# A change to a kernel

A Trainium2 kernel in raw Bass. Each change is traced through the code before it is run; then its result is given, and at the end why.

## The inputs

From the reference program:

~~~python
kernel_name = 'mk_decoder_preln_d1_seqx_r2_27ced6'
~~~

The reference program's inputs, by name, type and shape:

~~~text
x: float32 [4, 1024, 1024]
ctx_1024: float32 [4, 1024, 512]
L0_attn_Wq: float32 [1024, 1024]
L0_attn_Wk: float32 [1024, 1024]
L0_attn_Wv: float32 [1024, 1024]
L0_attn_Wo: float32 [1024, 1024]
L0_xattn_Wq: float32 [128, 512]
L0_xattn_bq: float32 [128]
L0_xattn_Wk: float32 [128, 512]
L0_xattn_bk: float32 [128]
L0_ffn_gate_weight: float32 [64, 1024]
L0_ffn_gate_up_proj: float32 [64, 768, 1024]
L0_ffn_down_proj: float32 [64, 1024, 384]
L0_ffn_similarity: float32 [64, 64]
~~~

## The kernel

This version passes the check below. Parts that the changes do not touch are left out, as marked.

~~~python
from contextlib import ExitStack
import numpy as np
import concourse.bass as bass
from concourse import mybir
F32 = mybir.dt.float32
F32R = mybir.dt.float32r
BF16 = mybir.dt.bfloat16
I32 = mybir.dt.int32
U32 = mybir.dt.uint32
ALU = mybir.AluOpType
ACT = mybir.ActivationFunctionType
AX = mybir.AxisListType
P = 128
B, S, H = 4, 1024, 1024
NH, HD = 16, 64
HB = H // P
TB = S // P
NP = NH // 2
# ... lines 19 to 22 left out
BANK = 512
GQ = BANK // P
EPS = 1e-5
MASKED = -1e30
START = 1
LOADED = 16
SUP = 4
PAD = SUP * P
class Memory:
    def __init__(self, nc, scope):
        self.nc, self.scope, self.sems = nc, scope, []
    def sb(self, name, shape, dt=F32):
        return self.scope.enter_context(self.nc.sbuf_tensor(name, shape, dt))
    def ps(self, name, shape, dt=F32):
        return self.scope.enter_context(self.nc.psum_tensor(name, shape, dt))
    def sem(self, name):
        self.sems.append(self.dma_sem(name))
        return self.sems[-1]
    def dma_sem(self, name):
        return self.scope.enter_context(self.nc.semaphore(name))
    def start_counts(self):
        with self.nc.Block() as block:
            @block.gpsimd
            def _(pool):
                for sem in self.sems:
                    pool.sem_inc(sem, START)
def raw(ap):
    return ap.bitcast(F32)
def stand_alone(eng, passed):
    eng.sem_inc(passed, 1)
def constants(nc, m):
    ident = m.sb("ident", [P, P])
    ident16 = m.sb("ident16", [P, P], BF16)
    mask16 = m.sb("mask16", [P, P], BF16)
    half = m.sb("minus_half", [P, TB])
    made = m.sem("const_made")
    passed = m.sem("passed")
    with nc.Block() as block:
        @block.gpsimd
        def _(pool):
            pool.memset(ident[:, :], 0.0).then_inc(made, 1)
            pool.memset(ident16[:, :], 0.0).then_inc(made, 1)
            pool.memset(mask16[:, :], 0.0).then_inc(made, 1)
            pool.memset(half[:, :], -0.5).then_inc(made, 1)
            pool.wait_ge(made, 4)
            for t in (ident, ident16):
                pool.affine_select(out=t[:, :], in_=t[:, :], compare_op=ALU.not_equal, fill=1.0,
                                   base=0, pattern=[[-1, P]], channel_multiplier=1).then_inc(made, 1)
            pool.affine_select(out=mask16[:, :], in_=mask16[:, :], compare_op=ALU.is_ge, fill=MASKED,
                               base=0, pattern=[[-1, P]], channel_multiplier=1).then_inc(made, 1)
            pool.wait_ge(made, 7)
    return ident, ident16, mask16, half, passed
def self_attention(nc, const, x, wqkv, cos, sin, attn_out):
    ident, ident16, mask16, half_power, passed = const
    HALF = S // 2
    UNITS = [(h, g) for h in range(2) for g in range(S // BANK)]
    NU = len(UNITS)
    KB = [GQ * (g + 1) for _, g in UNITS]
    STEPS = [(u, kb) for u in range(NU) for kb in range(KB[u])]
    NS = len(STEPS)
# ... lines 83 to 98 stand in the diff
    TILES = NP * (NS + 2) + 2 * TB
    def steps_from(u):
        return sum(KB[:u])
    def at_border(p):
        return p % NP >= NP - 2
    def chains_in(p):
# ... lines 105 to 110 stand in the diff
        u, kb = STEPS[s]
        if KB[u] == GQ:
            then = [(u + 1, kb + 1)] if kb + 1 < GQ else []
        else:
            then = [(u + 1, kb // 2)] if kb % 2 == 0 else [(u + 2, 0)] if kb == KB[u] - 1 else []
        return [(unit // NU, unit % NU, i) for unit, i in then if unit < NU or not last]
    def extra_tiles(p, s, more, last):
        tiles = []
# ... lines 119 to 122 left out
        if more and p in X_AT:
# ... lines 124 to 126 left out
    def tile_order(p, more, last):
        order = []
        for s in range(NS):
            order.append(("probs", s))
            order += extra_tiles(p, s, more, last)
        return {key: i for i, key in enumerate(order)}
    def first_tile(b, p, more):
        return b * TILES + (1 + p * (NS + 2) + TB * (more and p == NP - 1))
    with ExitStack() as scope:
        m = Memory(nc, scope)
        stats = m.sb("ln1_stats", [P, TB, 2, 6])
        mean_var = m.sb("ln1_mean_var", [P, TB, 2])
# ... lines 139 to 145 stand in the diff
        cos_sb = m.sb("cos_sb", [P, S])
# ... lines 147 to 154 stand in the diff
        inv_sum = m.sb("inv_sum", [P, NQ])
        probs = [m.sb(f"probs{g}", [P, GQ, BANK * (g + 1)]) for g in range(S // BANK)]
        first_load = m.sb("first_load", [2, 1])
# ... lines 158 to 160 left out
        out_t = m.sb("out_t", [P, 2, BANK])
        ps_s = m.ps("ps_s", [P, 2, 2 * BANK])
        ps_t = m.ps("ps_t", [P, 2, BANK])
# ... lines 164 to 177 stand in the diff
        o_half, o_ok, o_out = m.sem("o_half"), m.sem("o_ok"), [m.dma_sem(f"o_out{i}") for i in range(2)]
        PAIRS = B * NP
        def exists(j):
            return not isinstance(j, int) or j < PAIRS
# ... lines 182 to 195 left out
        def _(sp):
            def load_w(j, p, i, wait=True):
                if wait:
# ... lines 199 to 212 stand in the diff
                sp.wait_ge(rope_ok, START + j * 4 + n)
                for a in range(4):
                    sp.dma_start(turned[32 * a:32 * a + 32, :], proj[32 * (a ^ 1):32 * (a ^ 1) + 32, c % 2, :]).then_inc(turn_in, 16)
            for t in range(XS):
                sp.dma_start(x_tile[:, t, :], x[0, t * P:(t + 1) * P, :]).then_inc(x_in[t], 16)
# ... lines 218 to 221 left out
            for t in range(XS, TB):
                sp.wait_ge(xt_ok, START + t - XS + 1)
                sp.dma_start(x_tile[:, t - XS, :], x[0, t * P:(t + 1) * P, :]).then_inc(x_in[t - XS], 16)
# ... lines 225 to 227 left out
            turn_halves(0, 3, 2)
            load_w(1, 1, 0)
            load_w(1, 1, 1)
            turn_halves(0, 4, 3)
            for i in range(RAWS, NC):
                load_w(1, 1, i)
            def attention(b, p, more, last, first=False):
# ... lines 235 to 274 stand in the diff
                sp.wait_ge(w_in[k], START + 16 * LOADS * PAIRS)
        @block.gpsimd
        def _(pool):
            for i in range(2):
                pool.dma_start(first_load[i:i + 1, :], cos[0:1, 0:1]).then_inc(o_out[i], LOADED)
            def rest_of_w(j, i):
                pool.wait_ge(w_hi_ok, START + j * NC + i + 1)
                a = slice(KH * (i % 2), KH * (i % 2) + KH)
                pool.tensor_tensor(w_lo[:, i // 2, a, :], w_raw[:, i % RAWS, :, :], raw(w_hi[:, i // 2, a, :]), ALU.subtract).then_inc(w_lo_ok, 1)
            def find_rstd(b, t):
                pool.wait_ge(ln_step, START + (b * TB + t) * 3 + 3)
                stand_alone(pool, passed)
                pool.tensor_scalar(rstd[:, t:t + 1], mean_var[:, t, 1:2], EPS, 1.0, ALU.add, ALU.mult).then_inc(ln_eps, 1)
                pool.wait_ge(ln_eps, START + b * TB + t + 1)
                pool.tensor_tensor(rstd[:, t:t + 1], rstd[:, t:t + 1], half_power[:, 0:1], ALU.pow).then_inc(ln_rstd, 1)
            def ln1(b, t):
# ... lines 291 to 297 stand in the diff
                pool.wait_ge(o_ok, START + (b * NP + p) * NU + u + 1)
                pool.dma_start(attn_out[b, p, h * HD:(h + 1) * HD, g * BANK:(g + 1) * BANK],
                               out_t[h * HD:(h + 1) * HD, u % 2, :]).then_inc(o_out[u % 2], 16)
            def prologue():
                for t in range(TB):
                    if t < NC:
                        rest_of_w(0, t)
                    find_rstd(0, t)
                for i in range(4):
                    rest_of_w(1, i)
            def attention(b, p, more, last, first=False):
# ... lines 309 to 343 stand in the diff
            for i in range(2):
                pool.wait_ge(o_out[i], LOADED + 16 * PAIRS * NU // 2)
        @block.tensor
        def _(pe):
# ... lines 348 to 354 left out
            def project(j, p, c, steps, out):
                kind, half = chains_of(p)[c]
                a = slice(half * HALF, half * HALF + HALF)
                for n in steps:
                    k, term = divmod(n, 3)
                    if half == 0 and term == 0 and k % KH == 0:
                        pe.wait_ge(w_lo_ok, START + j * NC + kind * 2 + k // KH + 1)
                    xs, ws = ((xt_hi, w_hi), (xt_hi, w_lo), (xt_lo, w_hi))[term]
                    mm = pe.matmul(out[:, :], ws[:, kind, k, :], xs[:, k, a], start=(n == 0), stop=(n == 3 * HB - 1))
                if steps[-1] == 3 * HB - 1:
                    mm.then_inc(qkv_ok, 1)
            def scores(j, slot, u, i):
                h, g = UNITS[u]
# ... lines 368 to 386 stand in the diff
                for c in range(NC):
                    if c == 0:
                        pe.wait_ge(xt_lo_ok, START + GQ)
                    elif c == 3:
                        pe.wait_ge(xt_lo_ok, START + TB)
                    if c >= 2:
                        pe.wait_ge(qkv_read, START + c - 1)
                    stand_alone(pe, passed)
                    project(0, 0, c, range(3 * HB), ps_o if c % 2 else ps_qkv)
                    if c < 2:
                        turn_x(GQ + c)
                    elif c == 2:
# ... lines 399 to 412 left out
            def weigh_values(j, slot, s, tile):
                u, kb = STEPS[s]
# ... lines 415 to 423 left out
            def attention(b, p, more, last, first=False):
                j, slot = b * NP + p, p % 2
                tiles, base = tile_order(p, more, last), first_tile(b, p, more)
                for s, (u, kb) in enumerate(STEPS):
# ... lines 428 to 431 left out
                    at = tiles["probs", s]
                    pe.wait_ge(tile_lo_ok, START + (base + (at - 1)))
# ... lines 434 to 445 left out
                    for kind, a, e in extra_tiles(p, s, more, last):
                        at = tiles[kind, a, e]
                        pe.wait_ge(tile_lo_ok, START + (base + (at - 1)))
                        if kind == "v":
                            n = chains_of(p + a).index((V, e))
                            pe.wait_ge(qkv_read, START + (j + a) * NC + n + 1)
                            for r in range(GQ):
                                mm = pe.transpose(ps_t[:, (1 + at) % 2, r * P:(r + 1) * P], proj[:, n % 2, r * P:(r + 1) * P], ident[:, :])
                        else:
                            if e == 0:
# ... lines 456 to 469 stand in the diff
            def drain():
                weigh_values(PAIRS - 1, 1, NS - 1, first_tile(B - 1, NP - 1, False) + NS + 1)
            for_pairs(pe, prologue, attention, drain)
        @block.scalar
        def _(act):
            def split_w(j, p, i):
                act.wait_ge(w_in[i % RAWS], START + 16 * (j * LOADS + i // RAWS + 1))
                if i % 2 == 0 and p > 0:
                    act.wait_ge(qkv_ok, START + (j - 1) * NC + chains_of(p - 1).index((i // 2, 1)) + 1)
                a = slice(KH * (i % 2), KH * (i % 2) + KH)
                act.activation(w_hi[:, i // 2, a, :], w_raw[:, i % RAWS, :, :], ACT.Copy).then_inc(w_hi_ok, 1)
            def split_x(t):
                act.wait_ge(xt_ok, START + t + 1)
                act.activation(xt_hi[:, :, t * P:(t + 1) * P],
                               ps_s[:, t % 2, :].rearrange("p (k c) -> p k c", c=P), ACT.Copy).then_inc(xt_hi_ok, 1)
            def empty_bank(j, p, c, bank):
# ... lines 486 to 503 stand in the diff
                               ps_t[:, place, :].rearrange("p (t h d) -> p t h d", t=GQ, d=HD), ACT.Copy).then_inc(tile_hi_ok, 1)
            def split_next_x(b, p, t, part, tile, place):
                act.wait_ge(tile_ok, START + (tile + 1))
                if part == 0 and t % GQ == 0:
                    act.wait_ge(qkv_ok, START + (b * NP + NP - 1) * NC + (3 if t == 0 else NC))
                act.activation(xt_hi[:, GQ * part:GQ * part + GQ, t * P:(t + 1) * P],
                               ps_t[:, place, :].rearrange("p (k c) -> p k c", c=P), ACT.Copy).then_inc(tile_hi_ok, 1)
# ... lines 511 to 517 left out
            def normalise(j, u, i):
                h, g = UNITS[u]
                n = GQ * u + i
                keys = P * (GQ * g + i + 1)
                act.wait_ge(inv_ok, START + j * NQ + n + 1)
                act.activation(probs[g][:, i, 0:keys], probs[g][:, i, 0:keys], ACT.Copy, scale=inv_sum[:, n:n + 1]).then_inc(norm_ok, 1)
            def lo_summand(j, u):
# ... lines 525 to 527 left out
                act.activation(out_t[(1 - h) * HD:(2 - h) * HD, u % 2, :], ps_o[HD:P, :], ACT.Copy).then_inc(o_half, 1)
            def prologue():
# ... lines 530 to 552 left out
                normalise(0, 0, 3)
                exps(0, 1, 0)
                for i in range(4):
                    split_w(1, 1, i)
                normalise(0, 1, 0)
# ... lines 558 to 569 stand in the diff
                    elif not first:
                        act.wait_ge(pv_ok, START + j * NS - 1)
                    off = P * max(0, kb - GQ * g)
                    act.activation(pt_hi[:, s % 2, off:], ps_t[:, (1 + at) % 2, off:], ACT.Copy).then_inc(tile_hi_ok, 1)
                    for args in fresh:
                        normalise(*args)
                    fresh = []
                    if kb == 0 and u > 0:
                        lo_summand(j, u - 1)
                    elif s == 0 and not first:
                        lo_summand(j - 1, NU - 1)
                    for kind, a, e in extra_tiles(p, s, more, last):
                        at = tiles[kind, a, e]
                        if kind == "v":
# ... lines 584 to 597 stand in the diff
                lo_summand(PAIRS - 1, NU - 1)
            for_pairs(act, prologue, attention, drain)
        @block.vector
        def _(dve):
            def moments(b, t, tile, loaded, count):
                dve.wait_ge(loaded, count)
                for c in range(2):
                    dve.bn_stats(stats[:, t, c, :], tile[:, c * BANK:(c + 1) * BANK]).then_inc(ln_step, 1)
                dve.wait_ge(ln_step, START + (b * TB + t) * 3 + 2)
                stand_alone(dve, passed)
                dve.bn_aggr(mean_var[:, t, :], stats[:, t, :, :].rearrange("p a s -> p (a s)")).then_inc(ln_step, 1)
# ... lines 609 to 615 stand in the diff
                                  ALU.subtract, ALU.mult).then_inc(xn_ok, 1)
            def rest_of_x(t):
                dve.wait_ge(xt_hi_ok, START + t + 1)
# ... lines 619 to 646 stand in the diff
                dve.tensor_tensor(v[slot][:, a, :, 1, :], ps_t[:, place, :].rearrange("p (t h d) -> p t h d", t=GQ, d=HD),
                                  raw(v[slot][:, a, :, 0, :]), ALU.subtract).then_inc(tile_lo_ok, 1)
            def rest_of_next_x(t, part, tile, place):
                dve.wait_ge(tile_hi_ok, START + (tile + 1))
                a = slice(GQ * part, GQ * part + GQ)
                dve.tensor_tensor(xt_lo[:, a, t * P:(t + 1) * P], ps_t[:, place, :].rearrange("p (k c) -> p k c", c=P),
                                  raw(xt_hi[:, a, t * P:(t + 1) * P]), ALU.subtract).then_inc(tile_lo_ok, 1)
# ... lines 654 to 664 left out
            def add_parts(j, u):
                h, g = UNITS[u]
                dve.wait_ge(o_half, START + j * NU + u + 1)
# ... lines 668 to 673 stand in the diff
                        first_moments(t + 1)
                    ln1(t)
                    if t >= 1:
# ... lines 677 to 707 stand in the diff
                    for args in fresh:
                        invert(*args)
                    fresh = []
                    at = tiles["probs", s]
                    dve.wait_ge(tile_hi_ok, START + (base + (at + 1)))
                    off = P * max(0, kb - GQ * g)
                    dve.tensor_tensor(pt_lo[:, s % 2, off:], ps_t[:, (1 + at) % 2, off:], raw(pt_hi[:, s % 2, off:]),
                                      ALU.subtract).then_inc(tile_lo_ok, 1)
# ... lines 716 to 720 left out
                    elif s == 0 and not first:
                        add_parts(j - 1, NU - 1)
                    for kind, a, e in extra_tiles(p, s, more, last):
                        at = tiles[kind, a, e]
                        if kind == "v":
# ... lines 726 to 735 stand in the diff
                add_parts(PAIRS - 1, NU - 1)
            for_pairs(dve, prologue, attention, drain)
def mix_features(nc, const, logits, x, attn_out, wo, ctx_t, xw, xbias, gate, rows, out):
    ident, ident16, mask16, half, passed = const
    HALVES = H // BANK
# ... lines 741 to 745 left out
    with ExitStack() as scope:
# ... lines 747 to 768 left out
        mean_var = m.sb("mix_mean_var", [P, 2, 2])
        rstd = m.sb("mix_rstd", [P, 2])
# ... lines 771 to 775 left out
        zero_ok, zero_out = m.sem("zero_ok"), m.sem("zero_out")
        w_in = [m.sem(f"mix_w_in{i}") for i in range(4)]
        small_in = m.sem("mix_small_in")
        w_hi_ok, w_lo_ok = m.sem("mix_w_hi"), m.sem("mix_w_lo")
# ... lines 780 to 803 left out
        def _(sp):
# ... lines 805 to 826 left out
            def store_x3(g):
                row = PAD + g * P
                sp.wait_ge(ln_ok, START + nth_norm(3, g) + 1)
                sp.dma_start(rows[row:row + P, 0:H], work[:, 1, :]).then_inc(x3_out, 16)
# ... lines 831 to 881 left out
        def _(pool):
# ... lines 883 to 890 left out
        def _(pe):
# ... lines 892 to 895 left out
            def project_ctx(b, n):
                pe.wait_ge(ctx_lo, START + b * QUARTERS + 2 * n + 2)
                for w in range(2):
# ... lines 899 to 901 left out
                    for q in range(2):
                        hi, lo = ctx_sb[2 * n + q]
# ... lines 904 to 1015 left out
        def _(act):
# ... lines 1017 to 1030 left out
            def split_qk(b, n):
                for w in range(2):
                    act.wait_ge(proj_ok, START + (b * 2 + n) * 2 + w + 1)
                    act.activation(qk[:, 2 * w, n * BANK:(n + 1) * BANK], ps_r[:, w, :], ACT.Identity,
                                   bias=bias[:, w:w + 1]).then_inc(proj_hi, 1)
# ... lines 1036 to 1109 left out
        def _(dve):
            for k in range(HB + 1):
                dve.wait_ge(w_hi_ok, START + k + 1)
                dst, hi = (wo_lo[:, k - 1, :], wo_hi[:, k - 1, :]) if k else (t[:, :, :].rearrange("p c d -> p (c d)") for t in (xw_lo, xw_hi))
                dve.tensor_tensor(dst, raw_weights(k), raw(hi), ALU.subtract).then_inc(w_lo_ok, 1)
            dve.wait_ge(small_in, START + 32)
            def rest_of_ctx(b, q):
                dve.wait_ge(ctx_hi, START + b * QUARTERS + q + 1)
                hi, lo = ctx_sb[q]
                dve.tensor_tensor(lo, raw_ctx(q), raw(hi), ALU.subtract).then_inc(ctx_lo, 1)
            def rest_of_qk(b, n):
                for w in range(2):
                    dve.wait_ge(proj_hi, START + (b * 2 + n) * 2 + w + 1)
                    a = slice(n * BANK, (n + 1) * BANK)
                    dve.scalar_tensor_tensor(out=qk[:, 2 * w + 1, a], in0=ps_r[:, w, :], scalar=bias[:, w:w + 1],
                                             in1=raw(qk[:, 2 * w, a]), op0=ALU.add, op1=ALU.subtract).then_inc(proj_lo, 1)
# ... lines 1126 to 1145 left out
            def normalise(which, g):
                s = which - 2
                b, i = divmod(g, TB)
                dve.wait_ge(ln_rstd, START + nth_norm(which, g) + 1)
                if which == 2 and i == 0:
                    dve.wait_ge(r_ok, START + g)
                elif which == 2 and i == 1:
                    dve.wait_ge(et_ok, START + b * TB + TB - 1)
                elif which == 2:
                    dve.wait_ge(t2_ok, START + g)
                elif i == 0:
                    dve.wait_ge(et_ok, START + b * TB + TB)
                else:
                    dve.wait_ge(t3_ok, START + g)
                    dve.wait_ge(x3_out, START + g * 16)
                dst = first_x2 if which == 2 and i == 0 else work[:, s, :]
                dve.tensor_scalar(dst, res[:, g % 2, :], mean_var[:, s, 0:1], rstd[:, s:s + 1],
                                  ALU.subtract, ALU.mult).then_inc(ln_ok, 1)
# ... lines 1164 to 1222 left out
def route(nc, const, logits, lo16, hi16, starts, similarity, rows):
    ident, passed = const[0], const[-1]
# ... lines 1225 to 1227 left out
    with ExitStack() as scope:
# ... lines 1229 to 1271 left out
        def _(pool):
# ... lines 1273 to 1421 left out
def experts(nc, const, logits, lo16, hi16, starts, w_gu, w_down, rows, out):
    ident, passed = const[0], const[-1]
    N = B * TB
    W = 2 * P
    HALF = HB * W // 2
# ... lines 1427 to 1430 left out
    with ExitStack() as scope:
# ... lines 1432 to 1507 left out
        def _(sp):
# ... lines 1509 to 1534 left out
        def _(pool):
# ... lines 1536 to 1600 left out
        def _(pe):
# ... lines 1602 to 1720 left out
        def _(act):
# ... lines 1722 to 1814 left out
        def _(dve):
# ... lines 1816 to 1824 left out
            def start_list(n):
                dve.wait_ge(list_ps, START + n)
                hi = hi16[:, bass.ds(n, 1), :].rearrange("p a n -> p (a n)").unsqueeze(2)
# ... lines 1828 to 1844 left out
            def finish_list(n):
# ... lines 1846 to 1851 left out
                at = tails_before(dve, n) + n * SUP
# ... lines 1853 to 1897 left out
            def rest_of(e, c):
                for q in range(2):
# ... lines 1900 to 1902 left out
                    dve.tensor_tensor(gu_lo[:, c // 2, b], raw_w[:, c % RING, a], raw(gu_hi[:, c // 2, b]), ALU.subtract).then_inc(lo_ok, 1)
# ... lines 1904 to 1906 left out
            def super_block(e, t0, t1):
# ... lines 1908 to 1911 left out
                def rest_of_h(f):
                    dve.wait_ge(hs_hi_ok, START + e * FB + f + 1)
                    dve.tensor_tensor(hs_lo[:, f, :], act_s[:, :], raw(hs_hi[:, f, :]), ALU.subtract).then_inc(hs_lo_ok, 1)
# ... lines 1915 to 1955 left out
            def tail_block(e, t):
# ... lines 1957 to 1959 left out
                def rest_of_h(f):
                    dve.wait_ge(th_hi_ok, START + t * FB + f + 1)
                    dve.tensor_tensor(ht_lo[:, f, :], ps_h[:, f * P:(f + 1) * P], raw(ht_hi[:, f, :]), ALU.subtract).then_inc(th_lo_ok, 1)
# ... lines 1963 to 1980 left out
def rope_tables():
    inv = 1.0 / 10000.0 ** (np.arange(0, HD, 2, dtype=np.float32) / HD)
    freqs = np.einsum("i,j->ij", np.arange(S, dtype=np.float32), inv)
    emb = np.concatenate((freqs, freqs), axis=-1)
    c, s = np.cos(emb).astype(np.float32), np.sin(emb).astype(np.float32)
    s[:, :HD // 2] *= -1
# ... lines 1987 to 1993 stand in the diff
        "x": i["x"],
        "wqkv": tidy(qkv.transpose(4, 0, 1, 3, 2, 5)),
        "cos": cos, "sin": sin,
        "wo": tidy(i["L0_attn_Wo"].T),
        "ctx_t": tidy(i["ctx_1024"].transpose(0, 2, 1)),
        "xw": tidy(np.concatenate([i["L0_xattn_Wq"].T, i["L0_xattn_Wk"].T], 1)),
# ... lines 2000 to 2005 left out
def build(nc, x, wqkv, cos, sin, wo, ctx_t, xw, xbias, gate, similarity, w_gu, w_down, out):
    attn_out = nc.dram_tensor("attn_out", (B, NP, P, S), F32, kind="Internal").ap()
    rows = nc.dram_tensor("rows", (PAD + B * S, H + E), F32, kind="Internal").ap()
# ... lines 2009 to 2019 left out
def kernel(**inputs):
# ... lines 2021 to 2024 left out
    args = {n: nc.dram_tensor(n, a.shape, mybir.dt.from_np(a.dtype), kind="ExternalInput").ap() for n, a in arrays.items()}
# ... lines 2026 to 2029 left out
~~~

## The check

Each version is built for the chip and then run in the instruction-level simulator with its race detector on. The run must end, and the outputs must be finite and agree with the reference within bounds. A version can fail by a data race, a semaphore race, a deadlock, NaN or inf, wrong values, a read of memory that it has not written, or a refusal by the build. The simulator fills memory that was never written with NaN and refuses most reads of bytes that still belong to an earlier tile. The race detector takes semaphore waits and drains, with what follows from them, as order. Queue order serves between TensorE's matmuls and transposes, except in the row-tile case below; on another engine it does not order a compute instruction's write after an earlier compute instruction's read, whatever the distance. It also counts as data races, when nothing orders them, two engines on one PSUM bank and 32-partition quadrant, reads included; two matmuls from different row tiles of one tiling mode into one bank and quadrant; and two Pool instructions in which different Q7 cores both read or both write the same 16 partitions, the cores being counted from each operand's start partition. A wait on an engine's compute instruction covers its earlier compute instructions. Most reads of SBUF or PSUM bytes last written under another tensor's name are refused, padding included.

## Change 1, to the kernel above

~~~diff
--- before.py
+++ after.py
@@ -83,16 +83,21 @@
     NQ = GQ * NU
     NC = 6
     PER = NS // NC
-    Q, K, V = range(3)
+    K, Q, V = range(3)
     KH = HB // 2
-    STEADY = [(Q, 0), (K, 0), (Q, 1), (K, 1), (V, 0), (V, 1)]
-    BORDER = [(Q, 0), (K, 0), (V, 0), (Q, 1), (K, 1), (V, 1)]
-    ROPE_AT = {False: (5, 9, 15, 17), True: (5, 9, 17, 21)}
+    STEADY = [(K, 0), (Q, 0), (K, 1), (Q, 1), (V, 0), (V, 1)]
+    BORDER = [(K, 0), (Q, 0), (V, 0), (K, 1), (Q, 1), (V, 1)]
+    SCALED_AT = {False: (5, 9, 15, 18), True: (5, 9, 17, 21)}
+    ADDED_AT = {False: (6, 10, 16, 19), True: (6, 10, 18, 21)}
+    HI_AT = {False: (6, 10, 16, 20), True: (6, 10, 18, 21)}
+    LO_AT = {False: (7, 11, 17, 21), True: (7, 11, 19, 22)}
+    TWIN_AT = {False: {15: 1, 22: 3}, True: {15: 1, 22: 3}}
     V0_AT = {False: 21, True: 15}
-    V1_AT = 5
-    W_AT = {3: (1, 4), 5: (1, 5), 17: (2, 0), 19: (2, 1), 21: (2, 2), 23: (2, 3)}
-    X_AT = {6: ((13, 14), (16, 17), (19, 20), (22, 23)), 7: ((2, 3), (4, 6), (8, 9), (10, 11))}
-    MOMENTS_AT = {6: {10: 0, 13: 1, 17: 2, 20: 3, 23: 4}, 7: {2: 5, 6: 6, 8: 7}}
+    V1_AT = 3
+    W_AT = {4: (1, 4), 5: (1, 5), 18: (2, 0), 19: (2, 1), 22: (2, 2), 23: (2, 3)}
+    XN = GQ
+    X_AT = {6: ((13, 14), (16, 17), (18, 19), (20, 22)), 7: ((2, 3), (4, 5), (6, 7), (8, 9))}
+    MOMENTS_AT = {6: {4: 0, 6: 1, 8: 2, 10: 3, 16: 4, 20: 5, 23: 6}, 7: {3: 7}}
     RAWS = 2
     LOADS = NC // RAWS
     XS = GQ
@@ -105,6 +110,8 @@
         return BORDER if at_border(p) else STEADY
     def chains_of(p):
         return chains_in((p - 1) % NP)
+    def turns_of(p):
+        return turns_in((p - 1) % NP)
     def turns_in(p):
         return [i for i, (kind, half) in enumerate(chains_in(p)) if kind != V]
     def next_queries(s, last):
@@ -139,7 +146,7 @@
         rstd = m.sb("ln1_rstd", [P, TB])
         xt_hi = m.sb("xt_hi", [P, HB, S], F32R)
         xt_lo = m.sb("xt_lo", [P, HB, S], F32R)
-        x_next = m.sb("x_next", [P, 2, H])
+        x_next = m.sb("x_next", [P, XN, H])
         w_raw = m.sb("w_raw", [P, RAWS, KH, P])
         w_hi = m.sb("w_hi", [P, 3, HB, P], F32R)
         w_lo = m.sb("w_lo", [P, 3, HB, P], F32R)
@@ -147,8 +154,9 @@
         sin_sb = m.sb("sin_sb", [P, S])
         proj = m.sb("proj", [P, 2, HALF])
         turned = m.sb("turned", [P, HALF])
-        qk_hi = [m.sb(f"qk_hi{i}", [P, 4, S], F32R) for i in range(2)]
-        q_lo = [m.sb(f"q_lo{i}", [P, S], F32R) for i in range(2)]
+        q_hi = m.sb("q_hi", [P, 2, S], F32R)
+        q_lo = m.sb("q_lo", [P, 2, S], F32R)
+        k_hi_lo = [m.sb(f"k_hi_lo{i}", [P, 2, S], F32R) for i in range(2)]
         v = [m.sb(f"v{i}", [P, TB, 2, 2, HD], F32R) for i in range(2)]
         neg_max = m.sb("neg_max", [P, NQ])
         row_sum = m.sb("row_sum", [P, NQ])
@@ -164,14 +172,13 @@
         ps_o = m.ps("ps_o", [P, BANK])
         ps_qkv = m.ps("ps_qkv", [P, BANK])
         x_in = [m.sem(f"x_in{i}") for i in range(XS)]
-        next_in = [m.sem(f"next_in{i}") for i in range(2)]
         w_in = [m.sem(f"w_in{i}") for i in range(RAWS)]
         tab_in, turn_in = m.sem("tab_in"), m.sem("turn_in")
         ln_step, ln_eps, ln_rstd = m.sem("ln_step"), m.sem("ln_eps"), m.sem("ln_rstd")
         xn_ok, xt_ok, xt_hi_ok, xt_lo_ok = (m.sem(n) for n in ("xn_ok", "xt_ok", "xt_hi_ok", "xt_lo_ok"))
         w_hi_ok, w_lo_ok = m.sem("w_hi_ok"), m.sem("w_lo_ok")
         qkv_ok, qkv_read = m.sem("qkv_ok"), m.sem("qkv_read")
-        rope_step, rope_ok, qk_hi_ok, qk_lo_ok = (m.sem(n) for n in ("rope_step", "rope_ok", "qk_hi_ok", "qk_lo_ok"))
+        rope_step, rope_ok, qk_hi_ok, qk_lo_ok, twin_ok = (m.sem(n) for n in ("rope_step", "rope_ok", "qk_hi_ok", "qk_lo_ok", "twin_ok"))
         tile_ok, tile_hi_ok, tile_lo_ok = m.sem("tile_ok"), m.sem("tile_hi_ok"), m.sem("tile_lo_ok")
         s_ok, max_ok, exp_ok = m.sem("s_ok"), m.sem("max_ok"), m.sem("exp_ok")
         inv_ok, norm_ok, pv_ok = m.sem("inv_ok"), m.sem("norm_ok"), m.sem("pv_ok")
@@ -199,14 +206,11 @@
                     sp.wait_ge(w_lo_ok, START + (j * NC + (i - RAWS + 1)))
                 sp.dma_start(w_raw[:, i % RAWS, :, :], wqkv[p % NP, i // 2, i % 2, :, :, :]).then_inc(w_in[i % RAWS], 16)
             def load_next(b, t):
-                if t < 2:
-                    turned_x = first_tile(b, NP - 2, True)
-                elif t - 2 < GQ:
-                    turned_x = first_tile(b, NP - 2, True) + (tile_order(NP - 2, True, False)["x", t - 2, 1] + 1)
-                else:
-                    turned_x = first_tile(b, NP - 1, True) + (tile_order(NP - 1, True, False)["x", t - 2, 1] + 1)
+                turned_x = first_tile(b, NP - 2, True)
+                if t >= XN:
+                    turned_x = turned_x + (tile_order(NP - 2, True, False)["x", t - XN, 1] + 1)
                 sp.wait_ge(tile_ok, START + turned_x)
-                sp.dma_start(x_next[:, t % 2, :], x[b + 1, t * P:(t + 1) * P, :]).then_inc(next_in[t % 2], 16)
+                sp.dma_start(x_next[:, t % XN, :], x[b + 1, t * P:(t + 1) * P, :]).then_inc(x_in[t % XN], 16)
             def turn_halves(j, c, n):
                 sp.wait_ge(qkv_read, START + j * NC + c + 1)
                 stand_alone(sp, passed)
@@ -235,40 +239,34 @@
                 j = b * NP + p
                 c = turns_in(p)
                 if more and p == NP - 2:
-                    load_next(b, 0)
-                    load_next(b, 1)
+                    for t in range(XN):
+                        load_next(b, t)
+                if exists(j + 1):
+                    turn_halves(j + 1, c[0], 0)
                 if exists(j + 2):
                     load_w(j + 2, p + 2, 0)
-                if exists(j + 1):
-                    turn_halves(j + 1, c[0], 0)
-                if more and p == NP - 1:
-                    load_next(b, 6)
-                if exists(j + 2):
                     load_w(j + 2, p + 2, 1)
-                if more and p == NP - 1:
-                    load_next(b, 7)
                 if exists(j + 1):
                     turn_halves(j + 1, c[1], 1)
-                    turn_halves(j + 1, c[2], 2)
+                    if not at_border(p):
+                        turn_halves(j + 1, c[2], 2)
                 if more and p == NP - 2:
-                    load_next(b, 2)
-                if exists(j + 1) and not at_border(p):
-                    turn_halves(j + 1, c[3], 3)
+                    load_next(b, 4)
+                if exists(j + 1):
+                    turn_halves(j + 1, c[2 if at_border(p) else 3], 2 if at_border(p) else 3)
+                if more and p == NP - 2:
+                    load_next(b, 5)
                 if exists(j + 2):
                     load_w(j + 2, p + 2, 2)
-                if more and p == NP - 2:
-                    load_next(b, 3)
                 if exists(j + 1) and at_border(p):
                     turn_halves(j + 1, c[3], 3)
                 if exists(j + 2):
                     load_w(j + 2, p + 2, 3)
                 if more and p == NP - 2:
-                    load_next(b, 4)
+                    load_next(b, 6)
+                    load_next(b, 7)
                 if exists(j + 2):
                     load_w(j + 2, p + 2, 4)
-                if more and p == NP - 2:
-                    load_next(b, 5)
-                if exists(j + 2):
                     load_w(j + 2, p + 2, 5)
             for_pairs(sp, lambda: None, attention, lambda: None)
             for k in range(RAWS):
@@ -291,7 +289,7 @@
                 find_rstd(b, t)
                 pool.wait_ge(ln_rstd, START + b * TB + t + 1)
                 stand_alone(pool, passed)
-                pool.tensor_scalar(x_next[:, t % 2, :], x_next[:, t % 2, :], mean_var[:, t, 0:1], rstd[:, t:t + 1],
+                pool.tensor_scalar(x_next[:, t % XN, :], x_next[:, t % XN, :], mean_var[:, t, 0:1], rstd[:, t:t + 1],
                                    ALU.subtract, ALU.mult).then_inc(xn_ok, 1)
             def store(b, p, u):
                 h, g = UNITS[u]
@@ -309,35 +307,33 @@
                 j = b * NP + p
                 if not first:
                     store(b if p else b - 1, (p - 1) % NP, NU - 1)
-                if more and p == NP - 1:
-                    ln1(b + 1, 5)
                 if exists(j + 1):
                     rest_of_w(j + 1, 4)
-                store(b, p, 0)
+                if more and p == NP - 2:
+                    ln1(b + 1, 0)
                 if exists(j + 1):
                     rest_of_w(j + 1, 5)
+                store(b, p, 0)
                 if more and p == NP - 1:
-                    ln1(b + 1, 6)
                     ln1(b + 1, 7)
                 if more and p == NP - 2:
-                    ln1(b + 1, 0)
+                    ln1(b + 1, 1)
+                    ln1(b + 1, 2)
+                    ln1(b + 1, 3)
                 store(b, p, 1)
+                store(b, p, 2)
                 if more and p == NP - 2:
-                    ln1(b + 1, 1)
+                    ln1(b + 1, 4)
                 if exists(j + 2):
                     rest_of_w(j + 2, 0)
-                store(b, p, 2)
-                if more and p == NP - 2:
-                    ln1(b + 1, 2)
-                if exists(j + 2):
                     rest_of_w(j + 2, 1)
                 if more and p == NP - 2:
-                    ln1(b + 1, 3)
+                    ln1(b + 1, 5)
                 if exists(j + 2):
                     rest_of_w(j + 2, 2)
                     rest_of_w(j + 2, 3)
                 if more and p == NP - 2:
-                    ln1(b + 1, 4)
+                    ln1(b + 1, 6)
             def drain():
                 store(B - 1, NP - 1, NU - 1)
             for_pairs(pool, prologue, attention, drain)
@@ -368,19 +364,19 @@
                 n = GQ * u + i
                 qb = GQ * g + i
                 keys = P * (qb + 1)
-                rows = slice(h * HD, h * HD + HD)
                 for c in range(0, keys, BANK):
                     w = max(min(BANK, keys - c), 2 * P)
                     out = ps_s[:, n % 2, c:c + w]
-                    pe.matmul(out, qk_hi[slot][:, h, qb * P:(qb + 1) * P], qk_hi[slot][:, 2 + h, c:c + w],
+                    pe.matmul(out, q_hi[:, h, qb * P:(qb + 1) * P], k_hi_lo[slot][:, h, c:c + w],
                               start=True, stop=False, skip_group_check=True)
-                    pe.matmul(out, q_lo[slot][rows, qb * P:(qb + 1) * P], qk_hi[slot][rows, 2 + h, c:c + w],
+                    pe.matmul(out, q_lo[:, h, qb * P:(qb + 1) * P], k_hi_lo[slot][:, h, c:c + w],
                               start=False, stop=True, skip_group_check=True)
                 mm = pe.matmul(ps_s[:, n % 2, qb * P:(qb + 1) * P], ident16[:, :], mask16[:, :],
                                start=False, stop=True, skip_group_check=True)
                 mm.then_inc(s_ok, 1)
             def split_queries(j, g):
                 pe.wait_ge(qk_lo_ok, START + j * 4 + 2 * g + 2)
+                pe.wait_ge(twin_ok, START + j * 2 + g + 1)
             def prologue():
                 for t in range(GQ):
                     turn_x(t)
@@ -456,14 +452,14 @@
                                 pe.wait_ge(xn_ok, START + (b + 1) * TB + a + 1)
                             for r in range(GQ):
                                 k = GQ * e + r
-                                mm = pe.transpose(ps_t[:, (1 + at) % 2, r * P:(r + 1) * P], x_next[:, a % 2, k * P:(k + 1) * P], ident[:, :])
+                                mm = pe.transpose(ps_t[:, (1 + at) % 2, r * P:(r + 1) * P], x_next[:, a % XN, k * P:(k + 1) * P], ident[:, :])
                         mm.then_inc(tile_ok, 1)
                     if not last:
                         if place == 0:
                             pe.wait_ge(qkv_read, START + (j + 1) * NC + c)
                             if more and p == NP - 1 and c in (0, 3):
                                 pe.wait_ge(tile_lo_ok, START + (first_tile(b, 6, True) + tile_order(6, True, False)["x", 3, 1] + 1 if c == 0
-                                                                else base + tiles["x", 7, 1] + 1))
+                                                                else base + tiles["x", TB - 1, 1] + 1))
                         project(j + 1, p + 1, c, range(place * 6, place * 6 + 6), ps_qkv)
                     if place == PER - 1:
                         weigh_values(j, slot, s - 1, base + tiles["probs", s - 1] + 1)
@@ -486,18 +482,18 @@
                 kind, half = chains_of(p)[c]
                 act.wait_ge(qkv_ok, START + j * NC + c + 1)
                 if c >= 2 and chains_of(p)[c - 2][0] != V:
-                    act.wait_ge(qk_lo_ok, START + j * 4 + [i for i, (k, _) in enumerate(chains_of(p)) if k != V].index(c - 2) + 1)
+                    act.wait_ge(qk_lo_ok, START + j * 4 + turns_of(p).index(c - 2) + 1)
                 elif c < 2 and p != 0 or c < 2 and not isinstance(j, int):
                     act.wait_ge(qk_lo_ok, START + j * 4)
                 act.activation(proj[:, c % 2, :], bank[:, :], ACT.Copy, scale=HD ** -0.5 if kind == Q else 1.0).then_inc(qkv_read, 1)
             def split_qk(j, p, slot, n):
-                kind, half = [e for e in chains_of(p) if e[0] != V][n]
-                c = chains_of(p).index((kind, half))
+                c = turns_of(p)[n]
+                kind, half = chains_of(p)[c]
                 a = slice(half * HALF, half * HALF + HALF)
                 act.wait_ge(rope_ok, START + j * 4 + n + 1)
-                base = 0 if kind == Q else 2
-                act.activation(qk_hi[slot][0:HD, base, a], proj[0:HD, c % 2, :], ACT.Copy)
-                act.activation(qk_hi[slot][HD:P, base + 1, a], proj[HD:P, c % 2, :], ACT.Copy).then_inc(qk_hi_ok, 1)
+                hi = q_hi if kind == Q else k_hi_lo[slot]
+                act.activation(hi[0:HD, 0, a], proj[0:HD, c % 2, :], ACT.Copy)
+                act.activation(hi[HD:P, 1, a], proj[HD:P, c % 2, :], ACT.Copy).then_inc(qk_hi_ok, 1)
             def split_v(slot, half, tile, place):
                 act.wait_ge(tile_ok, START + (tile + 1))
                 act.activation(v[slot][:, GQ * half:GQ * half + GQ, :, 0, :],
@@ -558,12 +554,16 @@
             def attention(b, p, more, last, first=False):
                 j, slot = b * NP + p, p % 2
                 tiles, base = tile_order(p, more, last), first_tile(b, p, more)
-                rope = {s: n for n, s in enumerate(ROPE_AT[at_border(p)])}
+                hi_at = HI_AT[at_border(p)]
                 fresh = [] if first else [(j, 1, 0)]
                 for s, (u, kb) in enumerate(STEPS):
                     h, g = UNITS[u]
                     c, place = divmod(s, PER)
                     at = tiles["probs", s]
+                    if KB[u] > GQ and kb == KB[u] - 1:
+                        for args in fresh:
+                            normalise(*args)
+                        fresh = []
                     act.wait_ge(tile_ok, START + (base + (at + 1)))
                     if s > 0:
                         act.wait_ge(pv_ok, START + j * NS + s - 1)
@@ -584,14 +584,14 @@
                             split_v((slot + a) % 2, e, base + at, (1 + at) % 2)
                         else:
                             split_next_x(b, p, a, e, base + at, (1 + at) % 2)
-                    if not last and s - 1 in rope:
-                        split_qk(j + 1, p + 1, 1 - slot, rope[s - 1])
                     if s in W_AT and exists(j + W_AT[s][0]):
                         ahead, i = W_AT[s]
                         split_w(j + ahead, p + ahead, i)
                     for ahead, unit, i in next_queries(s, last):
                         exps(j + ahead, unit, i)
                         fresh.append((j + ahead, unit, i))
+                    if s in hi_at and not last:
+                        split_qk(j + 1, p + 1, 1 - slot, hi_at.index(s))
                     if place == PER - 1 and not last:
                         empty_bank(j + 1, p + 1, c, ps_qkv)
             def drain():
@@ -609,7 +609,7 @@
             def first_moments(t):
                 moments(0, t, x_tile[:, t % XS, :], x_in[t % XS], START + 16 * (t // XS + 1))
             def next_moments(b, t):
-                moments(b, t, x_next[:, t % 2, :], next_in[t % 2], START + 16 * ((b - 1) * GQ + t // 2 + 1))
+                moments(b, t, x_next[:, t % XN, :], x_in[t % XN], START + 16 * (b * (TB // XN) + t // XN + 1))
             def ln1(t):
                 dve.wait_ge(ln_rstd, START + t + 1)
                 dve.tensor_scalar(x_tile[:, t % XS, :], x_tile[:, t % XS, :], mean_var[:, t, 0:1], rstd[:, t:t + 1],
@@ -619,28 +619,34 @@
                 dve.tensor_tensor(xt_lo[:, :, t * P:(t + 1) * P],
                                   ps_s[:, t % 2, :].rearrange("p (k c) -> p k c", c=P),
                                   raw(xt_hi[:, :, t * P:(t + 1) * P]), ALU.subtract).then_inc(xt_lo_ok, 1)
-            def rotate(j, p, n):
-                c = [i for i, (k, _) in enumerate(chains_of(p)) if k != V][n]
-                half = chains_of(p)[c][1]
-                a = slice(half * HALF, half * HALF + HALF)
+            def scale_parts(j, p, n):
+                c = turns_of(p)[n]
+                a = slice(chains_of(p)[c][1] * HALF, chains_of(p)[c][1] * HALF + HALF)
                 dve.wait_ge(turn_in, START + (j * 4 + n + 1) * 64)
                 dve.tensor_tensor(turned[:, :], turned[:, :], sin_sb[:, a], ALU.mult).then_inc(rope_step, 1)
                 dve.tensor_tensor(proj[:, c % 2, :], proj[:, c % 2, :], cos_sb[:, a], ALU.mult).then_inc(rope_step, 1)
+            def add_turned(j, p, n):
+                c = turns_of(p)[n]
                 dve.wait_ge(rope_step, START + (j * 4 + n) * 2 + 2)
                 dve.tensor_tensor(proj[:, c % 2, :], proj[:, c % 2, :], turned[:, :], ALU.add).then_inc(rope_ok, 1)
             def rest_of_qk(j, p, slot, n):
-                kind, half = [e for e in chains_of(p) if e[0] != V][n]
-                c = chains_of(p).index((kind, half))
+                c = turns_of(p)[n]
+                kind, half = chains_of(p)[c]
                 a = slice(half * HALF, half * HALF + HALF)
                 dve.wait_ge(qk_hi_ok, START + j * 4 + n + 1)
                 if kind == Q:
-                    dve.tensor_copy(qk_hi[slot][HD:P, 0, a], qk_hi[slot][0:HD, 0, a])
-                    dve.tensor_copy(qk_hi[slot][0:HD, 1, a], qk_hi[slot][HD:P, 1, a])
-                    dve.tensor_tensor(q_lo[slot][0:HD, a], proj[0:HD, c % 2, :], raw(qk_hi[slot][0:HD, 0, a]), ALU.subtract)
-                    dve.tensor_tensor(q_lo[slot][HD:P, a], proj[HD:P, c % 2, :], raw(qk_hi[slot][HD:P, 1, a]), ALU.subtract).then_inc(qk_lo_ok, 1)
+                    dve.tensor_tensor(q_lo[0:HD, 0, a], proj[0:HD, c % 2, :], raw(q_hi[0:HD, 0, a]), ALU.subtract)
+                    dve.tensor_tensor(q_lo[HD:P, 1, a], proj[HD:P, c % 2, :], raw(q_hi[HD:P, 1, a]), ALU.subtract).then_inc(qk_lo_ok, 1)
                 else:
-                    dve.tensor_tensor(qk_hi[slot][HD:P, 2, a], proj[0:HD, c % 2, :], raw(qk_hi[slot][0:HD, 2, a]), ALU.subtract)
-                    dve.tensor_tensor(qk_hi[slot][0:HD, 3, a], proj[HD:P, c % 2, :], raw(qk_hi[slot][HD:P, 3, a]), ALU.subtract).then_inc(qk_lo_ok, 1)
+                    k = k_hi_lo[slot]
+                    dve.tensor_tensor(k[HD:P, 0, a], proj[0:HD, c % 2, :], raw(k[0:HD, 0, a]), ALU.subtract)
+                    dve.tensor_tensor(k[0:HD, 1, a], proj[HD:P, c % 2, :], raw(k[HD:P, 1, a]), ALU.subtract).then_inc(qk_lo_ok, 1)
+            def twin_queries(j, p, n):
+                half = chains_of(p)[turns_of(p)[n]][1]
+                a = slice(half * HALF, half * HALF + HALF)
+                dve.wait_ge(qk_hi_ok, START + j * 4 + n + 1)
+                dve.tensor_copy(q_hi[HD:P, 0, a], q_hi[0:HD, 0, a])
+                dve.tensor_copy(q_hi[0:HD, 1, a], q_hi[HD:P, 1, a]).then_inc(twin_ok, 1)
             def rest_of_v(slot, half, tile, place):
                 dve.wait_ge(tile_hi_ok, START + (tile + 1))
                 a = slice(GQ * half, GQ * half + GQ)
@@ -668,6 +674,7 @@
                 dve.tensor_tensor(out_t[h * HD:(h + 1) * HD, u % 2, :], ps_o[0:HD, :],
                                   out_t[(1 - h) * HD:(2 - h) * HD, u % 2, :], ALU.add).then_inc(o_ok, 1)
             def prologue():
+                dve.memset(raw(q_lo[:, :, :]), 0.0)
                 first_moments(0)
                 for t in range(TB):
                     if t + 1 < TB:
@@ -677,31 +684,37 @@
                         rest_of_x(t - 1)
                     if t == 5:
                         dve.wait_ge(tab_in, START + 32)
-                        rotate(0, 0, 0)
+                        scale_parts(0, 0, 0)
+                        add_turned(0, 0, 0)
                     elif t == 6:
                         rest_of_qk(0, 0, 0, 0)
-                rotate(0, 0, 1)
+                scale_parts(0, 0, 1)
+                add_turned(0, 0, 1)
                 rest_of_x(TB - 1)
                 rest_of_qk(0, 0, 0, 1)
+                twin_queries(0, 0, 1)
                 rest_of_v(0, 0, 0, 0)
                 maxima(0, 0, 0)
                 maxima(0, 0, 1)
                 invert(0, 0, 0)
-                rotate(0, 0, 2)
+                scale_parts(0, 0, 2)
+                add_turned(0, 0, 2)
                 invert(0, 0, 1)
                 rest_of_qk(0, 0, 0, 2)
                 maxima(0, 0, 2)
                 maxima(0, 0, 3)
                 invert(0, 0, 2)
-                rotate(0, 0, 3)
+                scale_parts(0, 0, 3)
+                add_turned(0, 0, 3)
                 invert(0, 0, 3)
                 rest_of_qk(0, 0, 0, 3)
+                twin_queries(0, 0, 3)
                 maxima(0, 1, 0)
                 invert(0, 1, 0)
             def attention(b, p, more, last, first=False):
                 j, slot = b * NP + p, p % 2
                 tiles, base = tile_order(p, more, last), first_tile(b, p, more)
-                rope = {s: n for n, s in enumerate(ROPE_AT[at_border(p)])}
+                border = at_border(p)
                 fresh = [] if first else [(j, 1, 0)]
                 for s, (u, kb) in enumerate(STEPS):
                     h, g = UNITS[u]
@@ -726,10 +739,15 @@
                             rest_of_v((slot + a) % 2, e, base + at, (1 + at) % 2)
                         else:
                             rest_of_next_x(a, e, base + at, (1 + at) % 2)
-                    if not last and s in rope:
-                        rotate(j + 1, p + 1, rope[s])
-                    if not last and s - 1 in rope:
-                        rest_of_qk(j + 1, p + 1, 1 - slot, rope[s - 1])
+                    if not last:
+                        if s in LO_AT[border]:
+                            rest_of_qk(j + 1, p + 1, 1 - slot, LO_AT[border].index(s))
+                        if s in TWIN_AT[border]:
+                            twin_queries(j + 1, p + 1, TWIN_AT[border][s])
+                        if s in SCALED_AT[border]:
+                            scale_parts(j + 1, p + 1, SCALED_AT[border].index(s))
+                        if s in ADDED_AT[border]:
+                            add_turned(j + 1, p + 1, ADDED_AT[border].index(s))
                     if more and s in MOMENTS_AT.get(p, {}):
                         next_moments(b + 1, MOMENTS_AT[p][s])
             def drain():
@@ -1987,7 +2005,7 @@
     return (np.ascontiguousarray(np.concatenate([c.T, c.T], 0)), np.ascontiguousarray(np.concatenate([s.T, s.T], 0)))
 def host_layout(i):
     i = {n: np.asarray(a) for n, a in i.items()}
-    qkv = np.stack([i[f"L0_attn_W{n}"].T.reshape(2, HB // 2, P, NP, P) for n in "qkv"], 0)
+    qkv = np.stack([i[f"L0_attn_W{n}"].T.reshape(2, HB // 2, P, NP, P) for n in "kqv"], 0)
     cos, sin = rope_tables()
     tidy = np.ascontiguousarray
     return {
~~~

### Trace

1. Hunks, in order.
- Constants: K, Q, V become 0, 1, 2. Chains run K before Q. `SCALED_AT`, `ADDED_AT`, `HI_AT`, `LO_AT` and `TWIN_AT` replace `ROPE_AT`. V1, weight, x and moments steps move, and XN = 4.
- `turns_of` is added.
- `x_next` grows to 4 slots. `qk_hi[2]` and `q_lo[2]` become single `q_hi` and `q_lo` plus `k_hi_lo[2]`.
- `next_in` is dropped in favour of `x_in`; `twin_ok` is added.
- SP: `load_next` waits and the DMA order change. Pool: `ln1` slot and order change.
- PE: `scores` uses full 128-row operands, and `split_queries` also waits on `twin_ok`.
- ACT: `split_qk` moves after `exps`, and an early `normalise` appears on a long unit's last step.
- DVE: `rotate` is split in two, `twin_queries` and a memset of `q_lo` are added, and the moments count changes.
- Host: weights are stacked "kqv".

2. Space. Before, per partition: `qk_hi` 2x16 KiB, `q_lo` 2x4, `x_next` 8, in all 48 KiB. After: `q_hi` 8, `q_lo` 8, `k_hi_lo` 2x8, `x_next` 16, in all 48 KiB. The sum does not move.

3. Arithmetic. For h=0, `q_hi[:,0]` holds q_hi in both row halves, and `k_hi_lo[:,0]` holds k_hi in rows 0:64 and k_lo in 64:128. The first matmul therefore gives hi·hi + hi·lo. The second uses `q_lo[:, 0]`, real in rows 0:64 and zero in 64:128, so only lo·hi is added. For h=1 the halves swap. Zeros come from `dve.memset(raw(q_lo[:, :, :]), 0.0)`, and later writes touch only `[0:HD,0]` and `[HD:P,1]`. Host "kqv" agrees with K, Q, V = range(3), and the scale stays tied to `kind == Q`.

4. Memset visibility. PE waits for `qk_lo_ok`, posted by later DVE instructions, and such a wait covers the memset. The DVE overwrite comes after its own `ln_step` waits, which also cover it. Is memset through an F32 view legal for an F32R matmul operand? The Trainium skill does not say. Zero is exact in either format, but a builder check on producers stays a small unknown.

5. Single-buffered queries: can pair j+1 overwrite q while pair j reads it? KB = 4,8,4,8, NS = 24. `next_queries` gives unit 1 rows 1..3 at steps 0..2, unit 2 rows at 4,6,8,10, unit 3 row 0 at 11 and rows 1..3 at 12..14, then next-pair unit 0 at 16,18,20,22 and unit 1 row 0 at 23. Units 0 and 2 have g=0 and use columns 0:512, last at step 10. Units 1 and 3 use 512:1024, last at step 14. Q0 is turn n=1, written by ACT at `HI_AT` step 10, and the diff moved `split_qk` below `exps`. The exponentials of (2,3) consume its finished scores (their wait is left out), so the write follows that read. Q1 is written at step 20 or 21, well after 14. DVE's `q_lo` and twin writes wait for `qk_hi_ok`, hence come later still.

6. The reverse order: ACT overwriting `q_hi` after DVE reads it. Twin and remainder reads for pair j precede `twin_ok` and `qk_lo_ok`, which PE awaits in `split_queries` before scores that ACT consumes. This path closes too.

7. Ready in time? Unit 0 of j+1 at step 16 needs `qk_lo_ok` j*4+2 (LO steps 7, 11) and twin 1 (step 15). Unit 1 at step 23 needs LO 21 (border 22) and twin at 22; DVE tests LO before TWIN in the step. Counts: two twins per pair, in order g=0, g=1, matching `START + j * 2 + g + 1`. The prologue issues n=1 and n=3.

8. Rope pipeline, steady: chain c is emptied at step 4c+3, so 3, 7, 11, 15 for K0, Q0, K1, Q1. Scales at 5, 9, 15, 18 follow. Turn n=3 needs rope 3, added at 16, before 18. Border chains are at indices 0, 1, 3, 4, emptied at 3, 7, 15, 19; scales at 5, 9, 17, 21. At 21 scale precedes add in DVE code, and ACT's split at 21 waits `rope_ok`. DVE's step-21 work needs only ACT's earlier part of that step, and LO is at 22. No cycle appears.

9. `proj` reuse. Steady c=4 at 19 needs qk_lo 3 (step 17), and c=5 at 23 needs 4 (step 21). Border c=3 at 15 needs 2 (step 11), and c=5 needs 3 (step 19). All precede.

10. x for the next batch. x0..x3 load at the start of p=6. Their second transposes are at 14, 17, 19, 22. `load_next(4..7)` waits for just those tiles; moments 4, 5, 6 are at 16, 20, 23 and 7 at step 3 of p=7. `x_in` receives two loads per slot per batch, so `16 * (b * (TB // XN) + t // XN + 1)` is right; prologue loads are the first two.

11. Pool order in p=6: `ln1` 0 (moments 4), w5 (ACT 5), store 0, `ln1` 1..3 (moments through 10), stores 1 and 2, `ln1` 4, w0 and w1 (ACT 18, 19), `ln1` 5 (20), w2 and w3 (22, 23), `ln1` 6 (23). Apart from store 0, ready at step 4, it is monotone in steps. In p=7, `ln1(7)` follows store 0, near step 5 and before the transpose at 8.

12. SP order in p=6: load 4 (14), turn n=2 (15), load 5 (17), w2 (after w0, 18), turn n=3 (19), w3 (19), loads 6 and 7 (19, 22), then w4 and w5. Each wait is met by others without needing a later SP item.

13. `xt_hi` overwrite: x0 at step 13 waits for three border chains, done at 11. x4 in p=7 at step 2 waits for all six. PE's c=3 at step 12 waits for `tiles["x", TB - 1, 1]`, produced at step 9. Step 3 of p=7 carries both V1 and an x tile; tile indices follow the common `extra_tiles` order, so banks still alternate.

14. Weights: `split_w(j+2,0)` overwrites K at 18, after K1 at 11 or 15; i=2 overwrites Q at 22, after Q1 at 15 or 19. Split 4 follows the previous pair's V1.

15. Early `normalise` at steps 11 and 23: it waits `inv_ok` for a row exponentiated one step earlier. DVE runs `invert` before waiting on `tile_hi_ok` of that step, so DVE does not depend on the blocked ACT copy. `fresh` is cleared, so nothing is done twice.

16. No fault appears on the printed lines. The riskiest access is ACT's write of single-buffered `q_hi` at step 10, closed by placing `if s in hi_at and not last:` after `exps`. Remaining doubt rests on left-out lines and the F32 memset of an F32R tensor. A pass is forecast.

Verdict before the run: it passes the check (chance of passing: 77 in 100).

### Result

The version passed the check. It also gave the right result on a Trainium2 chip.

## Why change 1 passed

A near version failed with a data race:

~~~text
RaceCondition: Serialization hazard (Pool instruction with Q7 core 0 writing SBUF partitions 64-79 then Pool instruction with Q7 core 4 writing SBUF partitions 64-79): the earlier instruction is Pool instruction #15 and engine Pool is only synchronized with Pool instructions through #12 when the current instruction issues; two Q7 cores both reading, or both writing, the same 16 SBUF partitions at the same time can corrupt data and hang the Pool engine (seen on trn2 hardware). Make the Pool engine wait for the earlier instruction's completion before it issues the current one.
Earlier instruction:
[cut]
~~~

From that version to this one (the hunks that bear on the fault; 4 others are left out):

~~~diff
--- before.py
+++ after.py
@@ -299,6 +298,4 @@
                                out_t[h * HD:(h + 1) * HD, u % 2, :]).then_inc(o_out[u % 2], 16)
             def prologue():
-                pool.memset(raw(q_lo[HD:P, 0, :]), 0.0).then_inc(zero_ok, 1)
-                pool.memset(raw(q_lo[0:HD, 1, :]), 0.0).then_inc(zero_ok, 1)
                 for t in range(TB):
                     if t < NC:
@@ -386,5 +383,4 @@
                 for c in range(NC):
                     if c == 0:
-                        pe.wait_ge(zero_ok, START + 2)
                         pe.wait_ge(xt_lo_ok, START + GQ)
                     elif c == 3:
@@ -679,4 +675,5 @@
                                   out_t[(1 - h) * HD:(2 - h) * HD, u % 2, :], ALU.add).then_inc(o_ok, 1)
             def prologue():
+                dve.memset(raw(q_lo[:, :, :]), 0.0)
                 first_moments(0)
                 for t in range(TB):
@@ -695,5 +692,4 @@
                 add_turned(0, 0, 1)
                 rest_of_x(TB - 1)
-                dve.wait_ge(zero_ok, START + 2)
                 rest_of_qk(0, 0, 0, 1)
                 twin_queries(0, 0, 1)
~~~

The place most easily broken is the zeroing of `q_lo`: both score matmuls now read all 128 rows, so the unused halves must be zero. This version does it with `dve.memset(raw(q_lo[:, :, :]), 0.0)`. DVE's own `ln_step` waits cover it before `rest_of_qk` overwrites the live halves, and PE waits in `split_queries` on `qk_lo_ok`, posted by later DVE instructions. The separate `zero_ok` waits on PE and DVE could therefore go.

The near version zeroed on Pool: `pool.memset(raw(q_lo[HD:P, 0, :]), 0.0)`. Its operand starts at partition 64, so core 0 writes 64-79. A Pool write starting at 0 and covering all 128 partitions gives 64-79 to core 4. The second memset spans only `[0:HD`, so the later instruction is likely `rest_of_w(0, 0)`, which writes `w_lo[:, i // 2, a, :]`. It waits on `w_hi_ok`, an ACT count that does not show the memset done; the message says Pool is synchronized only through #12 while the earlier write is #15.

The deciding rule, from the check and the message, is that two Pool cores must not write the same 16 partitions unordered. With the memset on DVE, the printed Pool compute operands of `self_attention` all start at partition 0.

The trace in hindsight. Step 4 decided the memset's order, and step 3 showed why the zeros matter. The trace did not see that the engine choice also avoids the Pool core hazard; its riskiest access was `q_hi`, whose recount holds: unit 2's last row is at step 10, where `exps` precedes `split_qk`. The space sum recounts to 48 KiB on both sides, and turn and tile steps agree with the tables. The pass settles the doubt on an F32-view memset of an F32R tensor for this build. Step 5 rests on the left-out wait in `exps`, step 7 on left-out PE lines placing the scores, and step 13 partly on left-out lines of `extra_tiles`.

To carry over. When a one-off fill of part of a tile is added, check on Pool whether its start partition differs from that of neighbouring Pool instructions with no wait on its completion; on another engine, check which existing wait covers it before its first reader and overwriter.
